# Final stage reworked: GpSimd adds the residual, and ScalarE takes over the squared sums and the normalizing pass of the second layer norm

A Trainium2 kernel in raw Bass, reviewed for correctness before it was run.

## The reference

~~~python
import numpy as np
import jax
import jax.numpy as jnp
def _softmax(x, axis=-1):
    return jax.nn.softmax(x, axis=axis)
def _gelu(x):
    return jax.nn.gelu(x, approximate=True)
def _silu(x):
    return jax.nn.silu(x)
def _sigmoid(x):
    return jax.nn.sigmoid(x)
def _layernorm(x, axis=-1, eps=1e-05):
    m = jnp.mean(x, axis=axis, keepdims=True)
    v = jnp.var(x, axis=axis, keepdims=True)
    return (x - m) / jnp.sqrt(v + eps)
def _scatter_add(tgt, idx, src, axis=0):
    return tgt.at[idx].add(src)
def _segment_sum(src, seg, n):
    return jax.ops.segment_sum(src, seg, n)
kernel_name = 'mk_gnn_resnorm_d2_gnn_r32_3bfae3'
def setup_inputs(seed: int=0):
    np.random.seed(seed)
    _w = jnp.asarray
    def _rec_inputs():
        import jax
        import jax.numpy as jnp
        _gk = jax.random.key(seed)
        x = -0.0003713 + 1 * jax.random.normal(jax.random.fold_in(_gk, 1), (3125, 128), jnp.float32)
        _s = jax.random.randint(jax.random.fold_in(_gk, 2), (25000,), 0, 3125, jnp.int32)
        _d = jax.random.randint(jax.random.fold_in(_gk, 3), (25000,), 0, 3125, jnp.int32)
        _loop = jnp.arange(3125, dtype=jnp.int32)
        src = jnp.concatenate([_s, _d, _loop])
        dst = jnp.concatenate([_d, _s, _loop])
        _o = jnp.argsort(dst, stable=True)
        src = src[_o]
        dst = dst[_o]
        edge_attr_128 = -5.16925e-05 + 1.00005 * jax.random.normal(jax.random.fold_in(_gk, 11), (53125, 128), jnp.float32)
        return (x, src, dst, edge_attr_128)
    x, src, dst, edge_attr_128 = _rec_inputs()
    def _L0_gnn_setup():
        import jax, jax.numpy as jnp
        import numpy as np
        N_NODES = 3125
        N_EDGES = 50000
        D = 128
        D_OUT = 128
        key = jax.random.key(seed)
        k1, k2, k3, k4 = jax.random.split(key, 4)
        x = jax.random.normal(k1, (N_NODES, D), dtype=jnp.float32)
        edge_index = jax.random.randint(k2, (2, N_EDGES), 0, N_NODES, dtype=jnp.int64)
        W = jax.random.normal(k3, (2 * D, D_OUT), dtype=jnp.float32) * 0.05
        b = jax.random.normal(k4, (D_OUT,), dtype=jnp.float32) * 0.05
        return {'x': x, 'edge_index': edge_index, 'W': W, 'b': b}
    _L0_gnn_all = _L0_gnn_setup()
    _L0_gnn_in = {k: v for k, v in _L0_gnn_all.items() if k in ('W', 'b')}
    del _L0_gnn_all
    def _L1_gnn_setup():
        import jax, jax.numpy as jnp
        import numpy as np
        N = 50000
        E = 25000
        D = 128
        H = 4
        C = 32
        NEG_SLOPE = 0.2
        key = jax.random.key(seed)
        ks = jax.random.split(key, 10)
        s = 1.0 / np.sqrt(D)
        return {'x': jax.random.normal(ks[0], (N, D), jnp.float32), 'edge_index': jax.random.randint(ks[1], (2, E), 0, N, dtype=jnp.int32), 'edge_attr': jax.random.normal(ks[2], (E, D), jnp.float32), 'W_l': jax.random.normal(ks[3], (D, H * C), jnp.float32) * s, 'b_l': jnp.zeros((H * C,), jnp.float32), 'W_r': jax.random.normal(ks[4], (D, H * C), jnp.float32) * s, 'b_r': jnp.zeros((H * C,), jnp.float32), 'W_e': jax.random.normal(ks[5], (D, H * C), jnp.float32) * s, 'att': jax.random.normal(ks[6], (H, C), jnp.float32) * (1.0 / np.sqrt(C)), 'bias': jnp.zeros((H * C,), jnp.float32)}
    _L1_gnn_all = _L1_gnn_setup()
    _L1_gnn_in = {k: v for k, v in _L1_gnn_all.items() if k in ('W_l', 'b_l', 'W_r', 'b_r', 'W_e', 'att', 'bias')}
    del _L1_gnn_all
    return {'x': x, 'src': src, 'dst': dst, 'edge_attr_128': edge_attr_128, 'L0_gnn_W': _L0_gnn_in['W'], 'L0_gnn_b': _L0_gnn_in['b'], 'L1_gnn_W_l': _L1_gnn_in['W_l'], 'L1_gnn_b_l': _L1_gnn_in['b_l'], 'L1_gnn_W_r': _L1_gnn_in['W_r'], 'L1_gnn_b_r': _L1_gnn_in['b_r'], 'L1_gnn_W_e': _L1_gnn_in['W_e'], 'L1_gnn_att': _L1_gnn_in['att'], 'L1_gnn_bias': _L1_gnn_in['bias']}
def reference(x, src, dst, edge_attr_128, L0_gnn_W, L0_gnn_b, L1_gnn_W_l, L1_gnn_b_l, L1_gnn_W_r, L1_gnn_b_r, L1_gnn_W_e, L1_gnn_att, L1_gnn_bias):
    import jax
    import jax.numpy as jnp
    def _L0_gnn_ref(x, edge_index, W, b):
        import jax, jax.numpy as jnp
        import numpy as np
        N_NODES = 3125
        N_EDGES = 50000
        D = 128
        D_OUT = 128
        row, col = (edge_index[0], edge_index[1])
        n = x.shape[0]
        agg = jax.ops.segment_sum(x[col], row, num_segments=n)
        deg = jax.ops.segment_sum(jnp.ones((row.shape[0],), dtype=x.dtype), row, num_segments=n)
        agg = agg / (deg[:, None] + 1e-06)
        h = jnp.concatenate([x, agg], axis=1)
        return jax.nn.relu(h @ W + b)
    def _L1_gnn_ref(x, edge_index, edge_attr, W_l, b_l, W_r, b_r, W_e, att, bias):
        import jax, jax.numpy as jnp
        import numpy as np
        N = 50000
        E = 25000
        D = 128
        H = 4
        C = 32
        NEG_SLOPE = 0.2
        n = x.shape[0]
        src, dst = (edge_index[0], edge_index[1])
        loop_sum = jax.ops.segment_sum(edge_attr, dst, num_segments=n)
        cnt = jax.ops.segment_sum(jnp.ones((src.shape[0],), x.dtype), dst, num_segments=n)
        loop_attr = loop_sum / jnp.maximum(cnt, 1.0)[:, None]
        loop_idx = jnp.arange(n, dtype=src.dtype)
        src_f = jnp.concatenate([src, loop_idx])
        dst_f = jnp.concatenate([dst, loop_idx])
        ea_f = jnp.concatenate([edge_attr, loop_attr], axis=0)
        x_l = (x @ W_l + b_l).reshape(n, H, C)
        x_r = (x @ W_r + b_r).reshape(n, H, C)
        e = (ea_f @ W_e).reshape(-1, H, C)
        s = jax.nn.leaky_relu(x_l[src_f] + x_r[dst_f] + e, negative_slope=NEG_SLOPE)
        alpha = jnp.einsum('ehc,hc->eh', s, att)
        amax = jax.ops.segment_max(alpha, dst_f, num_segments=n)
        ex = jnp.exp(alpha - amax[dst_f])
        denom = jax.ops.segment_sum(ex, dst_f, num_segments=n)
        alpha = ex / denom[dst_f]
        msg = x_l[src_f] * alpha[:, :, None]
        out = jax.ops.segment_sum(msg, dst_f, num_segments=n)
        return out.reshape(n, H * C) + bias
    edge_index = jnp.stack([src, dst])
    x = _layernorm(x + _L0_gnn_ref(x, edge_index, L0_gnn_W, L0_gnn_b), axis=-1)
    x = _layernorm(x + _L1_gnn_ref(x, edge_index, edge_attr_128, L1_gnn_W_l, L1_gnn_b_l, L1_gnn_W_r, L1_gnn_b_r, L1_gnn_W_e, L1_gnn_att, L1_gnn_bias), axis=-1)
    return x
_drawn_inputs = setup_inputs
def setup_inputs(seed=0):
    import zlib
    import numpy as np
    out = dict(_drawn_inputs(seed))
    spreads = {'L1_gnn_b_l': (0.0, 0.1), 'L1_gnn_b_r': (0.0, 0.77), 'L1_gnn_bias': (0.0, 0.1)}
    factors = {}
    for name, (base, spread) in spreads.items():
        noise = np.random.default_rng([zlib.crc32(name.encode()), seed]).standard_normal(out[name].shape)
        drawn = base * np.exp(spread * noise) if base else spread * noise
        out[name] = jnp.asarray(drawn.astype(out[name].dtype))
    for name, factor in factors.items():
        out[name] = (out[name] * factor).astype(out[name].dtype)
    return out
~~~

## The kernel before

This version passed the check below.

Parts that the change does not touch are left out, as marked.

~~~python
from contextlib import ExitStack
import concourse.bass as bass
from concourse import mybir
F32 = mybir.dt.float32
BF16 = mybir.dt.bfloat16
I32 = mybir.dt.int32
I16 = mybir.dt.int16
ALU = mybir.AluOpType
ACT = mybir.ActivationFunctionType
AX = mybir.AxisListType
P = 128
BANK = 512
U = 4
B = 6
B2 = 8
BIG = 2.0 ** 100
SLOPE = 0.2
LN_EPS = 1e-5
DEG_EPS = 1e-6
ROWW = 132
class Shapes:
    def __init__(self, n_nodes, n_edges, heads):
# ... lines 23 to 76 left out
def slot_flags(dve, g, m, step):
    def link(ins):
        dve.wait_ge(step.sem, step.inc(ins))
    K, NG, GS, H = g.K, g.NG, g.GS, g.H
# ... lines 81 to 97 left out
PHASES = ("buckets", "totals", "starts", "first pair", "pairs", "chunk 1", "chunk 2", "chunk 3", "chunk 4", "place", "window",
          "placed")
def layer0(nc, g, m, a):
    CR, CC, TE, K, NT, T = g.CR, g.CC, g.TE, g.K, g.NT, g.T
    NB = K // U
    K2, T2, NP = g.K2, g.T2, g.CC
    G2 = K2 // U
    CH = CR // 5
    AHEAD, RINGS = 4, 3
    OFF = 2.0 ** 17
# ... lines 108 to 113 left out
    END = when[-1] + 2
    phase_at = {(CR // U * (p - 1) + 1 + k, name): p for p in range(1, NP) for k, name in enumerate(PHASES)}
    windows = [slice(CR * p, CR * (p + 1) if p < NP - 1 else K) for p in range(NP)]
    ROWS = NP * T2 * P
    def gathers(s):
        return [q for q, at in enumerate(when) if at == s]
    with ExitStack() as ctx:
        def sb(name, shape, dt=F32):
            return ctx.enter_context(nc.sbuf_tensor(name, shape, dt))
        def sem(name):
            return ctx.enter_context(nc.semaphore(name))
        def psum(name, shape):
            return ctx.enter_context(nc.psum_tensor(name, shape, F32))
# ... lines 127 to 170 left out
        away = sb("away_s", [P, U])
        spare = m.x1[:].rearrange("p n d -> p (n d)")
        zero = spare[:, 0:ROWW]
        spread_base = spare[0:CR, ROWW:ROWW + CR * NT].rearrange("r (t b) -> r t b", b=NT)
# ... lines 175 to 210 left out
        MAIN = (NT - 1) * P
        COUNTED, ZEROED, PRESET = 8, 10, 13 + 2 * B
        FIRST_AT = 14
        CHUNK_BANKS = [ps_c, ps_x, ps_t, ps_g[:, 0:2, :].rearrange("p a w -> p (a w)"),
# ... lines 215 to 224 left out
        def _(sp):
# ... lines 226 to 236 left out
            for dst, src in (
# ... lines 238 to 243 left out
                (m.rows[0:1, 3, :], a["att"].rearrange("h c -> (h c)").unsqueeze(0)),
                (m.rows[0:1, 4, :], a["bias"].unsqueeze(0)),
            ):
                sp.dma_start(dst, src).then_inc(weights_in, 16)
# ... lines 248 to 309 left out
        def _(act):
# ... lines 311 to 320 left out
            def make_onehot(j):
                if j >= 1:
                    act.wait_ge(onehot_ready, j)
                for u in range(U):
                    act.activation(apart[:, u, :], m.column[0:TE, :], ACT.Abs, bias=m.dst_lo[0:TE, j * U + u:j * U + u + 1],
                                   scale=-1.0).then_inc(apart_ready, 1)
                act.wait_ge(apart_ready, (j + 1) * U)
                if j >= RINGS:
                    act.wait_ge(attr_summed, j - RINGS + 1)
                    act.wait_ge(turned, j - RINGS + 1)
                act.activation(onehot[j % RINGS][:], apart[:], ACT.Relu, bias=1.0, scale=-1.0).then_inc(onehot_ready, 1)
            def copy_turned(j):
                act.wait_ge(turned, j + 1)
# ... lines 334 to 372 left out
        def _(dve):
# ... lines 374 to 413 left out
            def place_chunk(p, c, bank):
                dve.wait_ge(chunk_summed, 5 * p + c + 1)
                if p and c == 0:
                    dve.wait_ge(place_turned, p)
                dve.tensor_reduce(place[:, c * CH:(c + 1) * CH],
                                  bank[0:TE, 0:CH * NT].rearrange("e (t b) -> e t b", b=NT), AX.X, ALU.max).then_inc(
                    chunk_placed, 1)
            def place_window(p):
# ... lines 422 to 547 left out
        def _(pe):
# ... lines 549 to 568 left out
            def sum_chunk(p, c, bank):
                pe.wait_ge(base_ready, p + 1)
                tiles = slice(c * CH, (c + 1) * CH)
                pe.matmul(bank[0:TE, 0:CH * NT], rank[:], in_bucket[:, tiles, :].rearrange("e t b -> e (t b)"),
                          start=True, stop=False)
                pe.matmul(bank[0:TE, 0:CH * NT], ones[:, 0:TE], spread_base[:, tiles, :].rearrange("r t b -> r (t b)"),
                          start=False, stop=True).then_inc(chunk_summed, 1)
            def turn_places(p):
# ... lines 577 to 695 left out
def center(vec, done, y, stats):
    D = y.shape[2]
    mean = stats[:, 0, :]
    vec.wait_ge(done.sem, done.inc(vec.tensor_reduce(mean, y, AX.X, ALU.add)))
    vec.wait_ge(done.sem, done.inc(vec.tensor_scalar(mean, mean, 1.0 / D, None, ALU.mult)))
    vec.wait_ge(done.sem, done.inc(vec.tensor_tensor(y, y, repeat(mean, 2, D), ALU.subtract)))
    return done.n
def find_variance(vec, done, square, stats):
    var = stats[:, 1, :]
    vec.wait_ge(done.sem, done.inc(vec.tensor_reduce(var, square, AX.X, ALU.add)))
    vec.wait_ge(done.sem, done.inc(vec.tensor_scalar(var, var, 1.0 / square.shape[2], LN_EPS, ALU.mult, ALU.add)))
    return done.n
def normalize(vec, done, y, stats):
    D = y.shape[2]
    rstd = stats[:, 2, :]
    vec.wait_ge(done.sem, done.inc(vec.reciprocal(rstd, rstd)))
    vec.wait_ge(done.sem, done.inc(vec.tensor_tensor(y, y, repeat(rstd, 2, D), ALU.mult)))
    return done.n
def nodes(nc, g, m):
    NT, D = g.NT, P
    CH, LAG = 5, 2
    NCH = NT // CH
    PLACES = 2 * NT
    SQUARE_AT, ROOT_AT = CH + 3, 2 * CH + 3
    assert NCH * CH == NT
    with ExitStack() as ctx:
        def sb(name, shape, dt=F32):
            return ctx.enter_context(nc.sbuf_tensor(name, shape, dt))
        def sem(name):
            return ctx.enter_context(nc.semaphore(name))
        pair_t = [sb(f"pair_t{b}", [P, 2, P]) for b in range(4)]
        square = sb("square", [P, NT, D])
        stats = sb("stats", [P, 3, NT])
        degree = sb("degree", [P, 2, NT])
        ps_t = [ctx.enter_context(nc.psum_tensor(f"ps_node_t{b}", [P, BANK], F32)) for b in range(3)]
        ps = [ctx.enter_context(nc.psum_tensor(f"ps_node{b}", [P, BANK], F32)) for b in range(3)]
        ps_att = ctx.enter_context(nc.psum_tensor("ps_att", [P, BANK], F32))
        ps_spare = ctx.enter_context(nc.psum_tensor("ps_spare", [P, BANK], F32))
        steps_sem, squared, sqrt_done = sem("node_steps"), sem("squared_n"), sem("sqrt_done")
        turned, copied, product, added, stored = (
            sem("node_turned"), sem("node_copied"), sem("node_product"), sem("node_added"), sem("node_stored"))
        table_out, att_ready = sem("table_out"), sem("att_ready")
        block = ctx.enter_context(nc.Block())
        step = Steps(steps_sem)
        src_mean, attr_mean, centered, variance, x1_ready = {}, {}, {}, {}, {}
        def chunk(c):
            return slice(c * CH, (c + 1) * CH)
        @block.vector
        def _(dve):
            def link(ins):
                dve.wait_ge(steps_sem, step.inc(ins))
            link(dve.tensor_scalar(degree[:, 0, :], m.src_sum[:, 0:NT, D], DEG_EPS, None, ALU.add))
            link(dve.tensor_scalar(degree[:, 1, :], m.attr_sum[:, 0:NT, D], 1.0, None, ALU.max))
            link(dve.reciprocal(degree[:], degree[:]))
            for which, sums, mean in ((0, m.src_sum, src_mean), (1, m.attr_sum, attr_mean)):
                for c in range(NCH):
                    mean[c] = step.inc(dve.tensor_tensor(
                        sums[:, chunk(c), 0:D], sums[:, chunk(c), 0:D], repeat(degree[:, which, chunk(c)], 2, D),
                        ALU.mult))
            dve.wait_ge(att_ready, 1)
            step.inc(dve.tensor_copy(m.att[:], ps_att[:, 0:D]))
            step.inc(dve.tensor_copy(m.bias[:], ps_att[:, D:2 * D]))
            for c in range(NCH + 2):
                for n in range(c * CH, min(c + 1, NCH) * CH):
                    dve.wait_ge(product, n + 1)
                    dve.scalar_tensor_tensor(m.x1[:, n, :], ps[n % 3][:, 0:D], 0.0, m.x[:, n, :],
                                             ALU.max, ALU.add).then_inc(added, 1)
                if c < NCH:
                    dve.wait_ge(added, (c + 1) * CH)
                    centered[c] = center(dve, step, m.x1[:, chunk(c), :], stats[:, :, chunk(c)])
                if 1 <= c <= NCH:
                    k = c - 1
                    dve.wait_ge(squared, k + 1)
                    variance[k] = find_variance(dve, step, square[:, chunk(k), :], stats[:, :, chunk(k)])
                if c >= 2:
                    k = c - 2
                    dve.wait_ge(sqrt_done, k + 1)
                    x1_ready[k] = normalize(dve, step, m.x1[:, chunk(k), :], stats[:, :, chunk(k)])
            for c in range(NCH):
                s = square[:, chunk(c), :]
                dve.wait_ge(stored, (c + 1) * CH)
                link(dve.tensor_tensor(s, s, m.x[:, chunk(c), :], ALU.add))
                link(dve.tensor_tensor(s, s, m.src_sum[:, chunk(c), 0:D], ALU.add))
                link(dve.scalar_tensor_tensor(s, s, SLOPE, s, ALU.mult, ALU.max))
                link(dve.tensor_tensor(s, s, repeat(m.att[:], 1, CH), ALU.mult))
                step.inc(dve.tensor_reduce(m.loop_score[:, chunk(c), :], s.rearrange("p n (h c) -> p n h c", h=g.H),
                                           AX.X, ALU.add))
        @block.scalar
        def _(act):
            def keep(n):
# ... lines 786 to 788 left out
                act.copy(m.src_sum[:, n, 0:D], part[:, D:2 * D])
                act.copy(square[:, n, :], part[:, 2 * D:3 * D]).then_inc(stored, 1)
            for k in range(PLACES):
                act.wait_ge(turned, k + 1)
                if k >= 4:
                    act.wait_ge(product, k - 3)
                act.copy(pair_t[k % 4][:], ps_t[k % 3][:, 0:2 * P].rearrange("p (c n) -> p c n", c=2)).then_inc(
                    copied, 1)
                c = (k - SQUARE_AT) // CH
                if (k - SQUARE_AT) % CH == 0 and 0 <= c < NCH:
                    act.wait_ge(steps_sem, centered[c])
                    act.activation(square[:, chunk(c), :], m.x1[:, chunk(c), :], ACT.Square).then_inc(squared, 1)
                c = (k - ROOT_AT) // CH
                if (k - ROOT_AT) % CH == 0 and 0 <= c < NCH:
                    act.wait_ge(steps_sem, variance[c])
                    act.activation(stats[:, 2, chunk(c)], stats[:, 1, chunk(c)], ACT.Sqrt).then_inc(sqrt_done, 1)
                if k >= NT + LAG + 1:
                    keep(k - NT - LAG - 1)
# ... lines 807 to 809 left out
        def _(sp):
            table = m.xl_rows.rearrange("(n p) d -> p n d", p=P)
            for c in range(NCH):
                sp.wait_ge(stored, (c + 1) * CH)
                sp.dma_start(table[:, chunk(c), :], m.x[:, chunk(c), :]).then_inc(table_out, 16)
            sp.wait_ge(table_out, 16 * NCH)
        @block.tensor
        def _(pe):
            pe.matmul(ps_att[:, 0:2 * D], m.ones_row[:], m.rows[0:1, 3:5, :].rearrange("p c d -> p (c d)"),
                      start=True, stop=True).then_inc(att_ready, 1)
            def turn(k):
                which, n = divmod(k, NT)
                pe.wait_ge(steps_sem, (src_mean, x1_ready)[which][n // CH])
                if k >= 3:
                    pe.wait_ge(copied, k - 2)
                first, second = ((m.x, m.src_sum), (m.x1, m.attr_sum))[which]
                pe.transpose(ps_t[k % 3][:, 0:P], first[:, n, :], m.ident[:])
                pe.transpose(ps_t[k % 3][:, P:2 * P], second[:, n, 0:D], m.ident[:]).then_inc(turned, 1)
            def multiply(k):
                pe.wait_ge(copied, k + 1)
                if k >= 3:
                    if k - 3 < NT:
                        pe.wait_ge(added, k - 2)
                    else:
                        pe.wait_ge(stored, k - 2 - NT)
                out, ones, left = ps[k % 3], m.ones_row[:], pair_t[k % 4]
                if k < NT:
# ... lines 837 to 851 left out
def attend(nc, g, m, a):
    TE, H, K, GS, NG = g.TE, g.H, g.K, g.GS, g.NG
    NB = K // U
    R = GS * H
    RING, LAG = 2 * B, 9
    W = P + 2 * H
    STATIC = 3 * B
    LOOPS = (NB - STATIC) // RING
    assert STATIC + LOOPS * RING == NB and K == NG * GS
    with ExitStack() as ctx:
        def sb(name, shape, dt=F32):
            return ctx.enter_context(nc.sbuf_tensor(name, shape, dt))
        def sem(name):
            return ctx.enter_context(nc.semaphore(name))
# ... lines 866 to 892 left out
        ps_e = ctx.enter_context(nc.psum_tensor("ps_ce", [P, BANK], F32))
        ps_t = ctx.enter_context(nc.psum_tensor("ps_ct", [P, BANK], F32))
        ps_s = [ctx.enter_context(nc.psum_tensor(f"ps_cs{b}", [P, BANK], F32)) for b in range(2)]
        ps_m = ctx.enter_context(nc.psum_tensor("ps_m", [P, U, BANK // 2], F32))
        ps_r = ctx.enter_context(nc.psum_tensor("ps_rows", [P, BANK], F32))
        ps_b = ctx.enter_context(nc.psum_tensor("ps_back", [P, BANK], F32))
# ... lines 899 to 908 left out
        onehot_ready, turned, turned_copied = sem("onehot_c_ready"), sem("turned_c"), sem("turned_c_copied")
        summed, z_ready, bent, weighed, scored = (
            sem("summed_c"), sem("z_ready"), sem("bent"), sem("weighed"), sem("scored"))
        message_ready, column_ready, summed_m, added = (
            sem("message_ready"), sem("column_ready"), sem("summed_m"), sem("added_m"))
# ... lines 914 to 916 left out
        change_ready, change_exp, seam_ready = sem("change_ready"), sem("change_exp"), sem("seam_ready")
        shift_ready, exp_done, turned_back, back_copied, max_ready, rescaled = (
            sem("shift_ready"), sem("exp_done"), sem("turned_back"), sem("back_copied"), sem("max_ready"),
            sem("rescaled"))
        preset = sem("preset_c")
# ... lines 922 to 944 left out
        def _(pool):
# ... lines 946 to 966 left out
            steps(pool, one_step)
            pool.tensor_tensor(m.x1[:], m.x1[:], repeat(m.bias[:], 1, g.NT), ALU.add)
        @block.scalar
        def _(act):
            def make_onehot(j, off):
                if off >= 1:
                    act.wait_ge(onehot_ready, j)
                for u in range(U):
                    act.activation(apart[:, u, :], m.column[0:TE, :], ACT.Abs, bias=m.dst_lo[0:TE, bass.ds(j * U + u, 1)],
                                   scale=-1.0).then_inc(apart_ready, 1)
                act.wait_ge(apart_ready, (j + 1) * U)
                if off >= RING:
                    act.wait_ge(summed_m, j - RING + 1)
                act.activation(onehot[off % RING][:], apart[:], ACT.Relu, bias=1.0, scale=-1.0).then_inc(onehot_ready, 1)
            def copy_turned(j, off):
                act.wait_ge(attr_turned, j + 1)
# ... lines 983 to 988 left out
            def one_step(i, off):
# ... lines 990 to 1006 left out
                if b == 1 and middle:
                    act.wait_ge(score_turned, grp)
                    act.copy(rows[:], ps_r[0:R, 0:2 * TE].rearrange("r (t e) -> r t e", t=2)).then_inc(rows_copied, 1)
                    act.wait_ge(rows_copied, grp)
                    act.activation(minus_last[:], rows[:, 1, TE - 1:TE], ACT.Copy, scale=-1.0).then_inc(away_ready, 1)
                    act.activation(away[:, 0, :], rows[:, 1, :], ACT.Identity, bias=rows[:, 1, 0:1], scale=-1.0).then_inc(
                        away_ready, 1)
                    act.wait_ge(away_ready, grp * 3 - 1)
                    act.activation(away[:, 1, :], rows[:, 1, :], ACT.Identity, bias=minus_last[:]).then_inc(away_ready, 1)
                    if off > 2 * B:
                        act.wait_ge(carry_ready, grp - 1)
# ... lines 1018 to 1024 left out
                if b == 2 and middle:
                    act.wait_ge(shift_ready, grp)
                    act.activation(shifted[:], shifted[:], ACT.Exp).then_inc(exp_done, 1)
                    act.wait_ge(turned_back, grp)
                    if off >= 3 * B:
# ... lines 1030 to 1032 left out
                if b == 5 and off < NB:
                    if off >= B:
                        act.wait_ge(score_turned, grp)
                    act.activation(slot_dst[:], repeat(m.dst_lo[0:TE, bass.ds(grp * GS, GS)], 1, H), ACT.Copy,
                                   scale=BIG).then_inc(dst_copied, 1)
            steps(act, one_step, STATIC - 2)
        @block.vector
        def _(dve):
            LINKS = 18
# ... lines 1042 to 1048 left out
            def find_runs(n, grp):
# ... lines 1050 to 1056 left out
                dve.tensor_tensor(run[:, 0, :], run[:, 0, :], run[:, 1, :], ALU.max).then_inc(run_ready, 1)
            def find_carries(n, grp, at):
                dve.wait_ge(ends_turned, grp)
                dve.tensor_tensor(carry_in[:, 0, :, 1:GS], last_row[:, :, 0:GS - 1],
                                  repeat(m.link[:, bass.ds(at, 1), 1:GS].rearrange("o g s -> o (g s)"), 1, H),
                                  ALU.add).then_inc(chain, 1)
                dve.tensor_tensor(carry_in[:, 0, :, 0], held[:],
                                  m.link[:, bass.ds(at, 1), 0].broadcast_to([1, H]),
                                  ALU.add).then_inc(chain, 1)
                dve.tensor_tensor(carry_in[:, 1, :, 0:GS - 1], first_row[:, :, 1:GS],
                                  repeat(m.link[:, bass.ds(at, 1), 1:GS].rearrange("o g s -> o (g s)"), 1, H),
                                  ALU.add).then_inc(chain, 1)
                dve.tensor_tensor(seam_row[:], m.column[0:1, :], m.dst_lo[0:1, bass.ds(at * GS, 1)].broadcast_to([1, P]),
                                  ALU.is_equal).then_inc(chain, 1)
                dve.tensor_copy(change8[:, H:2 * H], m.met[:, bass.ds(at, 1), :].rearrange("o g h -> o (g h)")).then_inc(
                    chain, 1)
                dve.wait_ge(chain, n + 8)
# ... lines 1074 to 1081 left out
                dve.sem_inc(carry_ready, 1)
                dve.scalar_tensor_tensor(change[:], carry[:, 1, :, 0], m.whole_ends[:, 0, bass.ds(at, 1)],
                                         first_row[:, :, 0], ALU.add, ALU.max).then_inc(chain, 1)
                dve.wait_ge(chain, n + 11)
# ... lines 1086 to 1088 left out
                dve.wait_ge(chain, n + 13)
                dve.tensor_scalar(change[:], change[:], m.begun[:, bass.ds(at, 1)], None, ALU.mult).then_inc(change_ready, 1)
                dve.scalar_tensor_tensor(held[:], carry[:, 0, :, GS - 1], m.whole_ends[:, 1, bass.ds(at, 1)],
                                         last_row[:, :, GS - 1], ALU.add, ALU.max).then_inc(chain, 1)
            def shift_scores(n, grp):
# ... lines 1094 to 1116 left out
            def one_step(i, off):
# ... lines 1118 to 1159 left out
                if 1 <= off <= NB:
# ... lines 1161 to 1163 left out
                    dve.wait_ge(bent, j)
                    dve.tensor_tensor(s[:], s[:], repeat(m.att[0:TE, :], 1, U), ALU.mult).then_inc(weighed, 1)
                    dve.wait_ge(weighed, j)
                    u0 = (off - 1) % B * U
                    if b == 1 and off > B:
                        dve.wait_ge(score_turned, grp)
                    dve.tensor_reduce(score[:, :, u0:u0 + U].rearrange("p h u -> p u h"),
                                      s[:].rearrange("p u (h c) -> p u h c", h=H), AX.X, ALU.add).then_inc(scored, 1)
                if b == 1 and middle:
                    find_carries(n, grp, grp - 1)
            steps(dve, one_step, STATIC - 1)
        @block.tensor
        def _(pe):
# ... lines 1177 to 1188 left out
                    pe.wait_ge(turned_copied, j)
                for u in range(U):
                    mm = pe.transpose(ps_t[:, u * TE:(u + 1) * TE], onehot[off % RING][:, u, :], m.ident[0:TE, 0:TE])
                mm.then_inc(turned, 1)
            def one_step(i, off):
                j, b, grp = i * RING + off, off % B, i * 2 + off // B
                middle = B <= off < NB + B
                w = off - LAG
                if off % 3 == 2 or off == 0:
                    if off < NB:
                        count = 2 if off == 0 else min(3, NB - off)
                        values = numbers(nc, pe, m.node_i, j * U, count * U, g.NT - 1)
                        numbers_of.update({("node", off + k): values[k * U:(k + 1) * U] for k in range(count)})
                if off % 3 == 2 or w == 0:
                    if 0 <= w < NB:
                        count = 2 if w == 0 else min(3, NB - w)
                        values = numbers(nc, pe, m.window_i, (i * RING + w) * U, count * U, U - 1)
                        numbers_of.update({("window", w + k): values[k * U:(k + 1) * U] for k in range(count)})
                if off == 0:
                    turn(0, 0)
                if off + 1 < NB:
                    turn(i, off + 1)
                if off < NB:
                    pe.wait_ge(attr_copied, j + 1)
                    pe.wait_ge(turned_copied, j + 1)
                    if off >= 2:
                        pe.wait_ge(z_ready, j - 1)
                    for u in range(U):
                        out = ps_s[off % 2][0:TE, u * P:(u + 1) * P]
                        pe.matmul(out, attr_t[off % 2][:, u, :], m.w_e[:], start=True, stop=False)
                        mm = pe.matmul(out, onehot_t[off % 2][:, u, :],
                                       m.src_sum[:, bass.ds(numbers_of["node", off][u], 1), 0:P], start=False, stop=True)
                    mm.then_inc(summed, 1)
                if b == 1 and middle:
                    pe.wait_ge(scored, (grp - 1) * B + B)
                    pe.wait_ge(dst_copied, grp)
                    if off > 2 * B:
                        pe.wait_ge(shift_ready, grp - 1)
                    pe.transpose(ps_r[0:R, 0:TE], score[:].rearrange("e h s -> e (h s)"), m.ident[0:TE, 0:TE])
                    pe.transpose(ps_r[0:R, TE:2 * TE], slot_dst[:].rearrange("e h s -> e (h s)"),
                                 m.ident[0:TE, 0:TE]).then_inc(score_turned, 1)
                if b == 2 and middle:
                    pe.wait_ge(carry_ready, grp)
                    if off > 2 * B:
                        pe.wait_ge(rescaled, grp - 1)
                    pe.sem_inc(begun_pe, 1)
                    for f in range(2):
                        mm = pe.transpose(ps_b[0:R, 200 + f:201 + f], carry[:, f].rearrange("o h s -> o (h s)"),
                                          m.ident[0:1, 0:1])
                    mm.then_inc(carry_turned, 1)
                if 0 <= w < NB:
                    pe.wait_ge(added, i * RING + w + 1)
                    clear_window(pe, m, ps_m, W)
                    pe.wait_ge(column_ready, i * RING + w + 1)
                    pe.wait_ge(message_ready, i * RING + w + 1)
                    for u in range(U):
                        mm = pe.matmul(ps_m[:, bass.ds(numbers_of["window", w][u], 1), 0:W], onehot[w % RING][:, u, :],
                                       message[w % 2][:, u, :], start=False, stop=(u == U - 1), skip_group_check=True)
                    mm.then_inc(summed_m, 1)
                if b == 1 and middle:
                    pe.wait_ge(run_ready, grp)
                    for f in range(2):
                        e = f * (TE - 1)
                        mm = pe.transpose(ps_r[0:1, 256 + f * R:256 + (f + 1) * R], run[:, 0, e:e + 1], m.ident[0:R, 0:R])
                    mm.then_inc(ends_turned, 1)
                if b == 2 and middle:
                    pe.wait_ge(exp_done, grp)
                    pe.transpose(ps_b[0:TE, 0:R], shifted[:], m.ident[0:R, 0:R])
                    pe.transpose(ps_b[0:TE, R:2 * R], run[:, 0, :], m.ident[0:R, 0:R])
                    pe.wait_ge(seam_ready, grp)
                    pe.matmul(ps_b[:, 208:208 + 2 * H], seam_row[:], change8[:], start=True, stop=True).then_inc(
                        turned_back, 1)
            steps(pe, one_step, STATIC - 1)
def finish(nc, g, m, out):
    NT, H, D = g.NT, g.H, P
    CH = 5
    NCH = NT // CH
    with ExitStack() as ctx:
        def sb(name, shape, dt=F32):
            return ctx.enter_context(nc.sbuf_tensor(name, shape, dt))
        def sem(name):
            return ctx.enter_context(nc.semaphore(name))
        top = sb("top", [P, NT, H])
        part = sb("part", [P, 2, NT, H])
        total = sb("total", [P, NT, H])
        square = sb("square_f", [P, NT, D])
        stats = sb("stats_f", [P, 3, NT])
        steps_sem, exp_done, loop_ready, squared, sqrt_done, stored = (
            sem("finish_steps"), sem("part_exp"), sem("loop_ready"), sem("squared"), sem("sqrt_f_done"),
            sem("out_stored"))
        block = ctx.enter_context(nc.Block())
        step = Steps(steps_sem)
        at = {}
        sums = m.message_sum[:, 0:NT]
        def chunk(c):
            return slice(c * CH, (c + 1) * CH)
        def weigh(engine, rows, which, c):
            by_head = rows.rearrange("p n (h c) -> p n h c", h=H)
            return engine.tensor_tensor(by_head, by_head, repeat(part[:, which, chunk(c), :], 3, D // H), ALU.mult)
        @block.vector
        def _(dve):
            def link(ins):
                dve.wait_ge(steps_sem, step.inc(ins))
            link(dve.tensor_scalar(total[:, :, 0], m.attr_sum[:, 0:NT, D], 0.0, -BIG, ALU.is_equal, ALU.mult))
            link(dve.tensor_tensor(part[:, 0], sums[:, :, D + H:D + 2 * H], repeat(total[:, :, 0], 2, H), ALU.add))
            link(dve.tensor_tensor(top[:], part[:, 0], m.loop_score[:], ALU.max))
            link(dve.tensor_tensor(part[:, 0], part[:, 0], top[:], ALU.subtract))
            link(dve.tensor_tensor(part[:, 1], m.loop_score[:], top[:], ALU.subtract))
            at["part"] = step.n
            dve.wait_ge(exp_done, 1)
            link(dve.tensor_tensor(total[:], sums[:, :, D:D + H], part[:, 0], ALU.mult))
            link(dve.tensor_tensor(total[:], total[:], part[:, 1], ALU.add))
            link(dve.reciprocal(total[:], total[:]))
            for w in (1, 0):
                link(dve.tensor_tensor(part[:, w], part[:, w], total[:], ALU.mult))
                at["weights", w] = step.n
            def add_up(c):
                y = m.x1[:, chunk(c), :]
                link(weigh(dve, sums[:, chunk(c), 0:D], 0, c))
                link(dve.tensor_tensor(y, y, sums[:, chunk(c), 0:D], ALU.add))
                dve.wait_ge(loop_ready, c + 1)
                link(dve.tensor_tensor(y, y, m.x[:, chunk(c), :], ALU.add))
                at["centered", c] = center(dve, step, y, stats[:, :, chunk(c)])
            for k in range(NCH + 2):
                if k < NCH:
                    add_up(k)
                if 1 <= k <= NCH:
                    dve.wait_ge(squared, k)
                    at["variance", k - 1] = find_variance(dve, step, square[:, chunk(k - 1), :],
                                                          stats[:, :, chunk(k - 1)])
                if k >= 2:
                    dve.wait_ge(sqrt_done, k - 1)
                    at["out", k - 2] = normalize(dve, step, m.x1[:, chunk(k - 2), :], stats[:, :, chunk(k - 2)])
        @block.gpsimd
        def _(pool):
            pool.wait_ge(steps_sem, at["weights", 1])
            for c in range(NCH):
                weigh(pool, m.x[:, chunk(c), :], 1, c).then_inc(loop_ready, 1)
        @block.scalar
        def _(act):
            act.wait_ge(steps_sem, at["part"])
            act.activation(part[:], part[:], ACT.Exp).then_inc(exp_done, 1)
            for k in range(NCH + 1):
                if k < NCH:
                    act.wait_ge(steps_sem, at["centered", k])
                    act.activation(square[:, chunk(k), :], m.x1[:, chunk(k), :], ACT.Square).then_inc(squared, 1)
                if k >= 1:
                    act.wait_ge(steps_sem, at["variance", k - 1])
                    act.activation(stats[:, 2, chunk(k - 1)], stats[:, 1, chunk(k - 1)], ACT.Sqrt).then_inc(
                        sqrt_done, 1)
        @block.sync
        def _(sp):
            main = out[0:(NT - 1) * P].rearrange("(n p) d -> p n d", p=P)
            for c in range(NCH):
                sp.wait_ge(steps_sem, at["out", c])
                last = min((c + 1) * CH, NT - 1)
                sp.dma_start(main[:, c * CH:last, :], m.x1[:, c * CH:last, :]).then_inc(stored, 16)
            sp.dma_start(out[(NT - 1) * P:g.N], m.x1[0:g.LAST, NT - 1, :]).then_inc(stored, 16)
            sp.wait_ge(stored, 16 * (NCH + 1))
def program(nc, a, out):
    g = Shapes(a["x"].shape[0], a["src"].shape[0], a["att"].shape[0])
    m = Tables()
    with ExitStack() as ctx:
        def sb(name, shape, dt=F32):
            return ctx.enter_context(nc.sbuf_tensor(name, shape, dt))
        D = a["x"].shape[1]
        m.x = sb("x_nodes", [P, g.NT, D])
        m.w0 = sb("w0", [P, 2, D])
        m.w_lr = sb("w_lr", [P, 2, D])
        m.w_e = sb("w_e", [P, D])
        m.rows = sb("rows", [1, 5, D])
        m.ones_row = sb("ones_row", [1, P])
        m.column = sb("column", [P, P])
        m.row_no = sb("row_no", [P, 1])
        m.ident = sb("ident", [P, P])
        m.node_i = sb("slot_node", [1, g.K], I32)
        m.tile_i = sb("slot_tile", [1, g.K], I32)
        m.base_i = sb("base_i", [1, g.K // U], I32)
        m.window_i = sb("window_i", [1, g.K], I32)
        m.zeros = sb("zeros", [P, 512], BF16)
        m.tile2_i = sb("pair_tile", [1, g.CC * g.K2], I32)
        m.base2_i = sb("pair_base", [1, g.CC * g.K2 // U], I32)
        m.window2_i = sb("pair_window", [1, g.CC * g.K2], I32)
        m.bucket2 = sb("pair_bucket", [P, g.CC * g.K2])
        m.dst_lo = sb("dst_lo", [P, g.K])
        m.first = sb("first", [P, g.K])
        m.src_idx = sb("src_idx", [g.TE, g.K], I32)
        m.place_idx = sb("place_idx", [P, g.K], I32)
        m.way = sb("way", [1, 2, g.NG, g.GS])
        m.link = sb("link", [1, g.NG, g.GS])
        m.met = sb("met", [1, g.NG, g.H])
        m.begun = sb("begun", [1, g.NG])
        m.whole_ends = sb("whole_ends", [1, 2, g.NG])
        m.end_rows = sb("end_rows", [4, 2, g.K])
        m.whole = sb("whole", [4, g.K])
        m.joined = sb("joined", [4, g.K])
        m.sorted_rows = nc.dram_tensor("sorted_rows", (g.CC * g.T2, P, ROWW), F32, kind="Internal").ap()
        m.att = sb("att_all", [P, D])
        m.bias = sb("bias_all", [P, D])
        m.x1 = sb("x1", [P, g.NT, D])
        m.loop_score = sb("loop_score", [P, g.NT, g.H])
        m.src_sum = sb("src_sum", [P, g.NT + U - 1, D + 1])
        m.xl_rows = nc.dram_tensor("xl_rows", (P * g.NT, D), F32, kind="Internal").ap()
        m.attr_sum = sb("attr_sum", [P, g.NT + U - 1, D + 1])
        layer0(nc, g, m, a)
        nodes(nc, g, m)
        m.message_sum = sb("message_sum", [P, g.NT + U - 1, D + 2 * g.H])
        attend(nc, g, m, a)
        finish(nc, g, m, out)
_NAMES = {
    "x": "x", "src": "src", "dst": "dst", "edge_attr_128": "ea", "L0_gnn_W": "W0", "L0_gnn_b": "b0",
    "L1_gnn_W_l": "W_l", "L1_gnn_b_l": "b_l", "L1_gnn_W_r": "W_r", "L1_gnn_b_r": "b_r", "L1_gnn_W_e": "W_e",
    "L1_gnn_att": "att", "L1_gnn_bias": "bias",
}
def kernel(**inputs):
    import numpy as _np
    import concourse.bacc as _bacc
    from concourse import mybir as _mybir
    from concourse.bass_utils import run_bass_kernel_spmd as _run
    nc = _bacc.Bacc("TRN2", target_bir_lowering=False, num_devices=1)
    arrays, aps = {}, {}
    for name, short in _NAMES.items():
        array = _np.ascontiguousarray(inputs[name])
        arrays[f"in_{short}"] = array
        aps[short] = nc.dram_tensor(f"in_{short}", array.shape, _mybir.dt.from_np(array.dtype),
                                    kind="ExternalInput").ap()
    out = nc.dram_tensor("out_0", inputs["x"].shape, _mybir.dt.float32, kind="ExternalOutput").ap()
    program(nc, aps, out)
    result = _run(nc, [arrays], core_ids=[0])
    return result.results[0]["out_0"]
~~~

## The change

The change takes work off VectorE in `finish`. GpSimd now adds the residual `m.x1` to its weighted self-loop term, so VectorE needs only one full-width add per chunk before reducing the mean. ScalarE computes the centred sum of squares with `ACT.Square`, `bias=-mean` and `accum_out`. It then writes the normalized rows in place as `x1 * rstd + (-mean * rstd)`. The five chunks are staggered across GpSimd, VectorE, ScalarE and the output DMAs with per-stage semaphores.

~~~diff
--- before.py
+++ after.py
@@ -1270,13 +1270,14 @@
             return ctx.enter_context(nc.semaphore(name))
         top = sb("top", [P, NT, H])
         part = sb("part", [P, 2, NT, H])
         total = sb("total", [P, NT, H])
-        square = sb("square_f", [P, NT, D])
-        stats = sb("stats_f", [P, 3, NT])
-        steps_sem, exp_done, loop_ready, squared, sqrt_done, stored = (
-            sem("finish_steps"), sem("part_exp"), sem("loop_ready"), sem("squared"), sem("sqrt_f_done"),
-            sem("out_stored"))
+        square = sb("square_f", [P, D])
+        mean, var, rstd, shift = (sb(name, [P, NT]) for name in ("mean_f", "var_f", "rstd_f", "shift_f"))
+        steps_sem, exp_done, loop_ready, centered, squared, sqrt_done, scaled, normal, stored = (
+            sem("finish_steps"), sem("part_exp"), sem("loop_ready"), sem("centered_f"), sem("squared"),
+            sem("sqrt_f_done"), sem("scaled_f"), sem("normal_f"), sem("out_stored"))
+        weighed, out_ready = sem("weighed"), sem("out_ready")
         block = ctx.enter_context(nc.Block())
         step = Steps(steps_sem)
         at = {}
         sums = m.message_sum[:, 0:NT]
@@ -1304,44 +1305,61 @@
                 at["weights", w] = step.n
             def add_up(c):
                 y = m.x1[:, chunk(c), :]
                 link(weigh(dve, sums[:, chunk(c), 0:D], 0, c))
-                link(dve.tensor_tensor(y, y, sums[:, chunk(c), 0:D], ALU.add))
                 dve.wait_ge(loop_ready, c + 1)
-                link(dve.tensor_tensor(y, y, m.x[:, chunk(c), :], ALU.add))
-                at["centered", c] = center(dve, step, y, stats[:, :, chunk(c)])
-            for k in range(NCH + 2):
+                link(dve.tensor_tensor(y, m.x[:, chunk(c), :], sums[:, chunk(c), 0:D], ALU.add))
+                link(dve.tensor_reduce(mean[:, chunk(c)], y, AX.X, ALU.add))
+                dve.tensor_scalar(mean[:, chunk(c)], mean[:, chunk(c)], -1.0 / D, None, ALU.mult).then_inc(centered, 1)
+            def scale(c):
+                dve.wait_ge(squared, CH * (c + 1))
+                dve.tensor_scalar(var[:, chunk(c)], var[:, chunk(c)], 1.0 / D, LN_EPS, ALU.mult, ALU.add).then_inc(
+                    normal, 1)
+                dve.wait_ge(sqrt_done, c + 1)
+                link(dve.reciprocal(rstd[:, chunk(c)], rstd[:, chunk(c)]))
+                dve.wait_ge(centered, c + 1)
+                dve.tensor_tensor(shift[:, chunk(c)], mean[:, chunk(c)], rstd[:, chunk(c)], ALU.mult).then_inc(scaled, 1)
+            for k in range(NCH + 1):
                 if k < NCH:
                     add_up(k)
-                if 1 <= k <= NCH:
-                    dve.wait_ge(squared, k)
-                    at["variance", k - 1] = find_variance(dve, step, square[:, chunk(k - 1), :],
-                                                          stats[:, :, chunk(k - 1)])
-                if k >= 2:
-                    dve.wait_ge(sqrt_done, k - 1)
-                    at["out", k - 2] = normalize(dve, step, m.x1[:, chunk(k - 2), :], stats[:, :, chunk(k - 2)])
+                if k >= 1:
+                    scale(k - 1)
         @block.gpsimd
         def _(pool):
             pool.wait_ge(steps_sem, at["weights", 1])
             for c in range(NCH):
-                weigh(pool, m.x[:, chunk(c), :], 1, c).then_inc(loop_ready, 1)
+                x, x1 = m.x[:, chunk(c), :], m.x1[:, chunk(c), :]
+                weigh(pool, x, 1, c).then_inc(weighed, 1)
+                pool.wait_ge(weighed, c + 1)
+                pool.tensor_tensor(x, x, x1, ALU.add).then_inc(loop_ready, 1)
         @block.scalar
         def _(act):
             act.wait_ge(steps_sem, at["part"])
             act.activation(part[:], part[:], ACT.Exp).then_inc(exp_done, 1)
-            for k in range(NCH + 1):
-                if k < NCH:
-                    act.wait_ge(steps_sem, at["centered", k])
-                    act.activation(square[:, chunk(k), :], m.x1[:, chunk(k), :], ACT.Square).then_inc(squared, 1)
-                if k >= 1:
-                    act.wait_ge(steps_sem, at["variance", k - 1])
-                    act.activation(stats[:, 2, chunk(k - 1)], stats[:, 1, chunk(k - 1)], ACT.Sqrt).then_inc(
-                        sqrt_done, 1)
+            def square_up(c):
+                act.wait_ge(centered, c + 1)
+                for n in range(c * CH, (c + 1) * CH):
+                    act.activation(square[:], m.x1[:, n, :], ACT.Square, bias=mean[:, n:n + 1],
+                                   accum_out=var[:, n:n + 1]).then_inc(squared, 1)
+            def root(c):
+                act.wait_ge(normal, c + 1)
+                act.activation(rstd[:, chunk(c)], var[:, chunk(c)], ACT.Sqrt).then_inc(sqrt_done, 1)
+            def shift_rows(c):
+                act.wait_ge(scaled, c + 1)
+                for n in range(c * CH, (c + 1) * CH):
+                    act.activation(m.x1[:, n, :], m.x1[:, n, :], ACT.Identity, bias=shift[:, n:n + 1],
+                                   scale=rstd[:, n:n + 1]).then_inc(out_ready, 1)
+            for c in range(NCH):
+                square_up(c)
+                if c >= 1:
+                    shift_rows(c - 1)
+                root(c)
+            shift_rows(NCH - 1)
         @block.sync
         def _(sp):
             main = out[0:(NT - 1) * P].rearrange("(n p) d -> p n d", p=P)
             for c in range(NCH):
-                sp.wait_ge(steps_sem, at["out", c])
+                sp.wait_ge(out_ready, CH * (c + 1))
                 last = min((c + 1) * CH, NT - 1)
                 sp.dma_start(main[:, c * CH:last, :], m.x1[:, c * CH:last, :]).then_inc(stored, 16)
             sp.dma_start(out[(NT - 1) * P:g.N], m.x1[0:g.LAST, NT - 1, :]).then_inc(stored, 16)
             sp.wait_ge(stored, 16 * (NCH + 1))
~~~

## The check

The check is the build for the chip, then a run in the instruction-level simulator with its race detector on. The run must end, and the outputs must be finite and agree with the reference within bounds. The ways it can end:

A. it passes
B. a data race: two accesses to the same memory (SBUF, PSUM or DRAM) that nothing orders, a PSUM bank conflict among them
C. a semaphore race: a wait that different increments can meet, or an increment or clear that is not ordered with a wait and can change what the wait sees
D. deadlock or hang: instructions wait on each other for ever, whether the build finds the cycle, the simulator stops, or the run times out
E. NaN or inf turns up in an output or on the way
F. wrong values: finite, but they differ from the reference by more than the check allows
G. a read of memory that was never written or still holds another tile's data, or an access out of bounds
H. the build refuses the kernel: no space, an operand or instruction that the hardware rules do not allow, or a check of the builder such as low-precision accumulation
I. the chip stops the program with an error

## The review, before the run

Sizes: N = 3125 gives NT = 25, with CH = 5 and NCH = 5. The last tile holds 53 real rows.

**Progress.**
- VectorE runs `add_up(0), add_up(1), scale(0), add_up(2), scale(1), …, add_up(4), scale(3), scale(4)`.
- ScalarE runs `square_up(0), root(0), square_up(1), shift_rows(0), root(1), …, square_up(4), shift_rows(3), root(4), shift_rows(4)`.
- `root(0)` waits for `normal >= 1`, which comes from `scale(0)` after `add_up(1)`. `add_up(1)` needs only `loop_ready >= 2` from GpSimd.
- `scale(0)` then waits for `sqrt_done >= 1`, and nothing in `root(0)` needs a later VectorE step.
- At the end, `square_up(4)` needs `centered >= 5` from `add_up(4)`, which precedes `scale(3)`. `scale(3)` needs `squared >= 20` and `sqrt_done >= 4`, both issued before `square_up(4)`. No cycle appears.

**Counts.**
- `squared` reaches 25 against a last wait of 25, and `out_ready` reaches 25 against `CH * (c + 1)` = 25.
- `centered`, `normal`, `sqrt_done`, `scaled`, `weighed` and `loop_ready` each reach 5 against a last wait of 5.
- `stored` gets 6 × 16 and is waited at `16 * (NCH + 1)` = 96.
- Each of the compute semaphores has one incrementing engine.

**`m.x1`.**
- GpSimd reads a chunk in `pool.tensor_tensor(x, x, x1, ALU.add).then_inc(loop_ready, 1)`. VectorE overwrites that chunk only after `dve.wait_ge(loop_ready, c + 1)`.
- The bias add from `attend` lies before the block boundary. GpSimd also waits on `steps_sem` for `at["weights", 1]`.
- ScalarE reads the chunk after `centered` and rewrites it after `scaled`. `scaled` follows `squared`, so the reads for the squares are finished.
- Output DMAs wait for `out_ready`, and nothing writes the rows afterwards.

**`m.x`.** The in-place multiply and the following add on GpSimd are separated by `pool.wait_ge(weighed, c + 1)`. VectorE reads only after `loop_ready`, which now comes from the add.

**Statistics.**
- `mean` is reduced under `link` and negated under `centered`, which both ScalarE and the later VectorE multiply wait for.
- `var` columns come from `accum_out`. VectorE waits for all five, scales in place and signals `normal` before the square root reads them.
- `rstd` goes from ScalarE to VectorE through `sqrt_done`. The in-place reciprocal is linked before the multiply that raises `scaled`.
- No statistic is read before it is written.

**Numerics.** `mean` holds −μ. `Square(x − μ)` sums to D·variance, and the 1/D scale and `LN_EPS` match the reference. The final affine gives (x − μ)·rstd. Everything is fp32. Padding rows follow the same formula, and epsilon keeps their root positive.

**Operands.** Bias and scale are `[P, 1]` fp32 columns, which ScalarE accepts. The function for the affine is `Identity`. `square_f` shrinks from 12.8 KB to 512 B per partition, so space is no concern. `finish` uses no PSUM.

**Least trusted place: the shared scratch `square[:]`.** All 25 Square activations write the same `[P, D]` tile, and the five of one chunk have no wait between them. Nothing ever reads the tile, every writer is ScalarE, and the Trainium skill (PSUM page) calls the ScalarE queue strict FIFO. The results therefore cannot depend on the overlap.

The risk is a detector that demands a completed wait even for a same-engine write after write. `make_onehot` waits on `onehot_ready` before rewriting `apart`, which is a same-engine write after read, so that strictness is possible. On the other side, `keep` in `nodes` signals only on its last copy, so in-order completion on ScalarE is already relied on.

A second, smaller doubt is `sem("weighed")`, which repeats a semaphore name from `attend`. That context has exited by then, but elsewhere the visible code never repeats a name between phases.

A: 57%, B: 26%, C: 2%, D: 2%, E: 1%, F: 3%, G: 1%, H: 7%, I: 1%.

Forecast: A.

## The result

The version failed with a data race.

~~~text
RaceCondition: Single-core race (core 0)
WRITE(square_f) without proper synchronization with prior op WRITE(square_f) which is Activation instruction #2033, but this WRITE is only synchronized with Activation instructions through #2032.
Prior Instruction I-38857 : ACT Activation wait:S[centered_f]>=1 out=[dt.float32@square_f_set:[[128, 128], [1, 128]], dt.float32@var_f_set:[[25, 128], [1, 1]]] in=[dt.float32@x1_set:[[3200, 128], [1, 128]], dt.float32@mean_f_set:[[25, 128], [1, 1]], 1, 0] func=ActivationFunctionType.Square  update:S[squared]++1
Current Instruction I-38858 : ACT Activation out=[dt.float32@square_f_set:[[128, 128], [1, 128]], dt.float32@var_f_set+1:[[25, 128], [1, 1]]] in=[dt.float32@x1_set+128:[[3200, 128], [1, 128]], dt.float32@mean_f_set+1:[[25, 128], [1, 1]], 1, 0] func=ActivationFunctionType.Square  update:S[squared]++1
~~~

## The repair

A later version passed the same check. Against the failing version:

~~~diff
--- before.py
+++ after.py
@@ -1265,19 +1265,19 @@
     NCH = NT // CH
     with ExitStack() as ctx:
         def sb(name, shape, dt=F32):
             return ctx.enter_context(nc.sbuf_tensor(name, shape, dt))
         def sem(name):
             return ctx.enter_context(nc.semaphore(name))
         top = sb("top", [P, NT, H])
         part = sb("part", [P, 2, NT, H])
         total = sb("total", [P, NT, H])
-        square = sb("square_f", [P, D])
+        square = sb("square_f", [P, NT, D])
         mean, var, rstd, shift = (sb(name, [P, NT]) for name in ("mean_f", "var_f", "rstd_f", "shift_f"))
         steps_sem, exp_done, loop_ready, centered, squared, sqrt_done, scaled, normal, stored = (
             sem("finish_steps"), sem("part_exp"), sem("loop_ready"), sem("centered_f"), sem("squared"),
             sem("sqrt_f_done"), sem("scaled_f"), sem("normal_f"), sem("out_stored"))
         weighed, out_ready = sem("weighed"), sem("out_ready")
         block = ctx.enter_context(nc.Block())
         step = Steps(steps_sem)
         at = {}
         sums = m.message_sum[:, 0:NT]
@@ -1332,19 +1332,19 @@
                 pool.wait_ge(weighed, c + 1)
                 pool.tensor_tensor(x, x, x1, ALU.add).then_inc(loop_ready, 1)
         @block.scalar
         def _(act):
             act.wait_ge(steps_sem, at["part"])
             act.activation(part[:], part[:], ACT.Exp).then_inc(exp_done, 1)
             def square_up(c):
                 act.wait_ge(centered, c + 1)
                 for n in range(c * CH, (c + 1) * CH):
-                    act.activation(square[:], m.x1[:, n, :], ACT.Square, bias=mean[:, n:n + 1],
+                    act.activation(square[:, n, :], m.x1[:, n, :], ACT.Square, bias=mean[:, n:n + 1],
                                    accum_out=var[:, n:n + 1]).then_inc(squared, 1)
             def root(c):
                 act.wait_ge(normal, c + 1)
                 act.activation(rstd[:, chunk(c)], var[:, chunk(c)], ACT.Sqrt).then_inc(sqrt_done, 1)
             def shift_rows(c):
                 act.wait_ge(scaled, c + 1)
                 for n in range(c * CH, (c + 1) * CH):
                     act.activation(m.x1[:, n, :], m.x1[:, n, :], ACT.Identity, bias=shift[:, n:n + 1],
                                    scale=rstd[:, n:n + 1]).then_inc(out_ready, 1)
~~~

## Which parts matter

Each of these was run through the same check:

- only the part of the repair at lines 1274 to 1274 (from `square = sb("square_f", [P, D])`) of the failing version: was refused by the build ("AssertionError: activation free size mismatch: AP[0] has 3200 elements per partition, AP[1] has 128 elements per partition /   line 1415, in program: finish(nc, g, m, out) /   line 1334, in finish: @block.scalar")
- only the part of the repair at lines 1341 to 1341 (from `act.activation(square[:], m.x1[:, n, :], ACT.Square, bias=mean[:, n:n `) of the failing version: was refused by the build ("IndexError: too many indices for AP: access pattern is 2-dimensional, but 3 were indexed /   line 1415, in program: finish(nc, g, m, out) /   line 1334, in finish: @block.scalar")

## Why

**The fault.** The change shrinks the scratch to `square = sb("square_f", [P, D])` and splits the square into one activation per node tile. All 25 activations name the same output, `square[:]`. In `square_up(c)` the only wait stands before the loop: `act.wait_ge(centered, c + 1)`. Inside the loop five activations follow each other, each with `.then_inc(squared, 1)`, and ScalarE waits on nothing between them.

**The reported pair.**
- The prior instruction I-38857 carries `wait:S[centered_f]>=1` and writes `square_f_set` and `var_f_set` at offset 0. It is `square_up(0)` with n = 0.
- The current instruction I-38858 carries no wait, writes `var_f_set+1` and reads `x1_set+128`. It is n = 1 of the same chunk.
- Both outputs have the same access pattern, `square_f_set:[[128, 128], [1, 128]]`, so they cover the same bytes.

The detector counts what the engine has waited for. The last wait before n = 1 is the `centered` wait taken before n = 0. That wait can only cover work finished before `add_up(0)` raised `centered`. It cannot cover the write of n = 0, so the tool says the write is "only synchronized with Activation instructions through #2032" while the prior one is #2033. Instruction #2032 is probably the `ACT.Exp`, which precedes in ScalarE's order and which VectorE waits for through `exp_done`; the message does not name it.

**How far it reaches.** The increments of `squared` come back to ScalarE only by a detour. VectorE waits in `scale(c)` for `squared` to reach `CH * (c + 1)` and then raises `normal`; ScalarE waits for that in `root(c)`. `root(c)` comes before `square_up(c + 1)` in code order, so writes of different chunks are ordered. The unordered writes are those within a chunk: ten pairs, four of them adjacent, in each of five chunks. The tool stopped at the first.

The version before had one Square per chunk, each into its own `square[:, chunk(k), :]`, so no two writes shared bytes.

**The repair.** `square = sb("square_f", [P, NT, D])` gives each node tile its own plane, and `square[:, n, :]` makes each activation use it. With 25 disjoint outputs there is no overlap left to order. This cures the race by removing the reuse; it adds no wait. The `var` columns were already disjoint, and nothing reads `square`, so the values are not touched.

The two lines form one edit. The declaration alone was refused for "activation free size mismatch", 3200 elements against 128. The index alone was refused with an `IndexError`. The part runs therefore show only that each line needs the other to build. The repair has no other lines, and it passed, so no other fault in the change stops the check.

Keeping the small tile and waiting on `squared` before each rewrite should also order the writes: not run. It would make each activation wait for the one before.

## On a chip

Harm to the output is unlikely: the code never reads `square`, and `var` and `m.x1` are written to separate columns and rows, so the order in which the scratch writes land cannot change a result. This rests on the code alone; nothing was run on a chip, and the checker's objection is the only failure shown.

## The review in hindsight

The review named the cause, the shared `square[:]` with no wait among the five writes of a chunk, and even the detector's likely objection, but forecast A.

The sentence "The results therefore cannot depend on the overlap." is true of the values, but the check also runs a race detector, and here it asked whether the overlapping writes were ordered, not whether anyone reads them. The step that went wrong is the weighing that followed, which left the race at 26%.

The reassurance was "strict FIFO". That gives the order of issue; it does not say that one write has completed before the next instruction starts, and the Trainium skill (ScalarE: Activation LUTs) states that back-to-back ACTIVATEs overlap by about 93 ns.

The argument from `keep` did not carry over either. An increment on the last of several copies tells a waiter that the earlier ones are done, and the waiter still waits. Here n = 1 waits for nothing after n = 0.

The visible code pointed the other way. GpSimd's new pair writes `x` twice with `pool.wait_ge(weighed, c + 1)` between. In `attend`, `act.wait_ge(rows_copied, grp)` stands between a ScalarE copy and ScalarE's own read. `link` makes VectorE wait on itself after each step.

The counts, the progress argument and the handoffs of `m.x1`, `m.x` and the statistics were sound: the repaired version passed with all of them unchanged.

## What to carry to other kernels

When one instruction over a whole chunk is split into several, check every output operand of the pieces, including a throwaway tile that is written beside the accumulator output and never read. Here the race detector refused two ScalarE writes to the same SBUF bytes with no completed wait between them, although nobody reads the bytes; for each such pair, check which wait orders the two writes or whether the destinations can be made disjoint. An increment on each write did not order these writes among themselves, because the writing engine did not wait on it between them, directly or through another engine's signal.
